# A change to a kernel

A Trainium2 kernel in raw Bass. Each change is traced through the code before it is run; then its result is given, and at the end why.

## The inputs

From the reference program:

~~~python
kernel_name = 'mk_seq_preln_d1_jaxref_r4_16c52b'
_drawn_inputs = setup_inputs
def setup_inputs(seed: int=0):
    np.random.seed(seed)
    _w = jnp.asarray
    def _L0_attn_setup():
        import jax, jax.numpy as jnp
        import numpy as np
        B, N, D = (2, 512, 256)
        H, DH = (16, 64)
        SOFTCLAMP = 50.0
        SCALE = DH ** (-0.5)
        key = jax.random.key(seed)
        ks = jax.random.split(key, 5)
        std = D ** (-0.5)
        return {'x': jax.random.normal(ks[0], (B, N, D), dtype=jnp.float32), 'Wq': jax.random.normal(ks[1], (H * DH, D), dtype=jnp.float32) * std, 'Wk': jax.random.normal(ks[2], (H * DH, D), dtype=jnp.float32) * std, 'Wv': jax.random.normal(ks[3], (H * DH, D), dtype=jnp.float32) * std, 'Wo': jax.random.normal(ks[4], (D, H * DH), dtype=jnp.float32) * std}
    _L0_attn_in = _L0_attn_setup()
    def _L0_ffn_setup():
        import jax, jax.numpy as jnp
        import numpy as np
        D, FF, E, K = (256, 256, 8, 2)
        B, S = (4, 256)
        def _gelu(x):
            return jax.nn.gelu(x, approximate=False)
        key = jax.random.key(seed)
        ks = jax.random.split(key, 12)
        s = 0.02
        return {'x': jax.random.normal(ks[0], (B, S, D), jnp.float32), 'gate_w': jax.random.normal(ks[1], (D, E), jnp.float32) * s, 'gate_b': jnp.zeros((E,), jnp.float32), 'sw1': jax.random.normal(ks[2], (D, FF), jnp.float32) * s, 'sb1': jnp.zeros((FF,), jnp.float32), 'sw2': jax.random.normal(ks[3], (FF, D), jnp.float32) * s, 'sb2': jnp.zeros((D,), jnp.float32), 'w1': jax.random.normal(ks[4], (E, D, FF), jnp.float32) * s, 'b1': jnp.zeros((E, FF), jnp.float32), 'w2': jax.random.normal(ks[5], (E, FF, D), jnp.float32) * s, 'b2': jnp.zeros((E, D), jnp.float32)}
    _L0_ffn_in = _L0_ffn_setup()
    _d = {'L0_attn_x': _L0_attn_in['x'], 'L0_attn_Wq': _L0_attn_in['Wq'], 'L0_attn_Wk': _L0_attn_in['Wk'], 'L0_attn_Wv': _L0_attn_in['Wv'], 'L0_attn_Wo': _L0_attn_in['Wo'], 'L0_ffn_gate_w': _L0_ffn_in['gate_w'], 'L0_ffn_gate_b': _L0_ffn_in['gate_b'], 'L0_ffn_sw1': _L0_ffn_in['sw1'], 'L0_ffn_sb1': _L0_ffn_in['sb1'], 'L0_ffn_sw2': _L0_ffn_in['sw2'], 'L0_ffn_sb2': _L0_ffn_in['sb2'], 'L0_ffn_w1': _L0_ffn_in['w1'], 'L0_ffn_b1': _L0_ffn_in['b1'], 'L0_ffn_w2': _L0_ffn_in['w2'], 'L0_ffn_b2': _L0_ffn_in['b2']}
    _x0 = _d['L0_attn_x']
    _d['L0_attn_x'] = jax.random.normal(jax.random.fold_in(jax.random.key(seed), 1), (16, 512, 256), dtype=_x0.dtype)
    del _x0
    return _d
def setup_inputs(seed=0):
    import zlib
    import numpy as np
    out = dict(_drawn_inputs(seed))
    spreads = {'L0_ffn_gate_b': (0.0, 0.521),
     'L0_ffn_sb1': (0.0, 0.536),
     'L0_ffn_sb2': (0.0, 0.1),
     'L0_ffn_b1': (0.0, 0.8),
     'L0_ffn_b2': (0.0, 0.332)}
    factors = {'L0_ffn_w1': 4.301, 'L0_ffn_w2': 4.011}
    for name, (base, spread) in spreads.items():
        noise = np.random.default_rng([zlib.crc32(name.encode()), seed]).standard_normal(out[name].shape)
        drawn = base * np.exp(spread * noise) if base else spread * noise
        out[name] = jnp.asarray(drawn.astype(out[name].dtype))
    for name, factor in factors.items():
        out[name] = (out[name] * factor).astype(out[name].dtype)
    return out
~~~

## The kernel

This version passes the check below. Parts that the changes do not touch are left out, as marked.

~~~python
from contextlib import ExitStack
import concourse.bass as bass
from concourse import mybir
F32 = mybir.dt.float32
F32R = mybir.dt.float32r
I32 = mybir.dt.int32
ALU = mybir.AluOpType
ACT = mybir.ActivationFunctionType
AX = mybir.AxisListType
P = 128
D = 256
DC = D // P
NSEQ, N = 16, 512
NT = N // P
TOKENS = NSEQ * N
H, DH = 16, 64
PAIRS = H // 2
# ... lines 18 to 23 left out
E = 8
K = 2
# ... lines 26 to 28 left out
RSQRT_GUESS = float(0x5F3759DF)
NEWTON = 3
LN_STEPS = 4 + 3 * NEWTON
SCORE_UNITS = [[(0, 0)], [(1, 0), (3, N - P)], [(2, 0)]]
UNIT_COLS = [N, N, N // 2]
REGION = TOKENS + P
IDLE_ROW = E * REGION
ROWS = IDLE_ROW + P
GOES_TO, WEIGHT = (D + 3, 0), (D + 2, 1)
TOKEN, BASE = 2, D + 4
FIRST, SECOND = slice(TOKEN, BASE + D), slice(0, TOKEN + D)
ROW = BASE + D
# ... lines 41 to 46 stand in the diff
        return [("scores", i, p, u) for u in UNIT_ORDER]
    units = [("turn1", 0, 0, 0), ("qk", 0, 0, 0)]
    for i in range(NSEQ):
        for p in range(PAIRS):
            units += scores(i, p)
            if p + 1 < PAIRS:
                units += [("qk", i, p + 1, 0)]
            elif i + 1 < NSEQ:
                units += [("qk", i + 1, 0, 0)]
            if i >= 1 and p in FFN_UNITS:
                units += [(kind, i - 1, 0, 0) for kind in FFN_UNITS[p]]
            if i + 1 < NSEQ and p == 6:
# ... lines 59 to 63 left out
    units += [(kind, NSEQ - 1, 0, 0) for kind in LAST_UNITS]
# ... lines 65 to 77 left out
def block_program(nc, x, wqT, wkT, wvT, woT, gate_w, gate_b_rows, w1s, w1, w2s, w2,
                  b1s_cols, bias_cols, out):
    first = nc.dram_tensor("first", (ROWS, FIRST_ROW), F32).ap()
    second = nc.dram_tensor("second", (ROWS, SECOND_ROW), F32).ap()
    base = nc.dram_tensor("base", (ROWS, D), F32).ap()
    with ExitStack() as ctx:
        def sb(name, shape, dt=F32, stack=ctx):
            return stack.enter_context(nc.sbuf_tensor(name, shape, dt))
        def ps(name, shape):
            return ctx.enter_context(nc.psum_tensor(name, shape, F32))
        def sem(name):
            return ctx.enter_context(nc.semaphore(name))
# ... lines 90 to 92 left out
        with ExitStack() as arena:
            w_e1 = [sb(f"w_e1{s}", [P, DC, E * FF], F32R, arena) for s in ("h", "l")]
            w_e2 = [sb(f"w_e2{s}", [P, FC, E * D], F32R, arena) for s in ("h", "l")]
        with ExitStack() as arena:
            sb("under_e1_raw", [P, DC, E * FF], F32, arena)
            raw_e1 = sb("raw_e1", [P, DC, E * FF], F32, arena)
            sb("under_e2_raw", [P, FC, E * D], F32, arena)
            raw_e2 = sb("raw_e2", [P, FC, E * D], F32, arena)
        with ExitStack() as arena:
            raw = {}
            for name, n in sizes.items():
                sb(f"under_{name}_raw", [P, n], F32, arena)
                raw[name] = sb(f"{name}_raw", [P, n], F32, arena)
        split = {name: [sb(f"{name}{s}", [P, n], F32R) for s in ("h", "l")] for name, n in sizes.items()}
        w_k, w_q, w_v = ([w[:, :].rearrange("p (c f) -> p c f", c=DC) for w in split[name]]
                         for name in ("w_k", "w_q", "w_v"))
        w_o = [w[:, :].rearrange("p (k d) -> p k d", k=PAIRS) for w in split["w_o"]]
        w_g = [w[:, 0:GATE + P] for w in split["w_1"]]
        w_1 = [w[:, GATE:].rearrange("p (c f) -> p c f", c=DC) for w in split["w_1"]]
        w_2 = [w[:, :].rearrange("p (c d) -> p c d", c=FC) for w in split["w_2"]]
        sb2_rows = sb("sb2_rows", [P, D], F32R)
# ... lines 114 to 121 stand in the diff
        token_ids = sb("token_ids", [P, NT], I32)
        tile_no = sb("tile_no", [P, 1])
        region = sb("region", [P, K, E])
        weights_at = sb("weights_at", [P, K, E])
        with ExitStack() as under:
            gelu = sb("gelu", [P, FC, N], F32, under)
        x2T = [sb(f"x2T{s}", [P, DC, N], F32R) for s in ("h", "l")]
        hT = [x2T[1], x2T[0]]
        row = sb("row", [P, NT, ROW])
# ... lines 131 to 141 left out
        logit = sb("logit", [P, NT, E])
        norm1 = sb("norm1", [P, NT, 1])
        prob8 = sb("prob8", [P, NT, E])
        greater = sb("greater", [P, NT, E, E])
        equal = sb("equal", [P, NT, E, E])
        rank = sb("rank", [P, NT, E])
        chosen = sb("chosen", [P, K, NT, E], F32R)
        place = sb("place", [P, K, NT, E])
        taken = sb("taken", [P, K, NT + 1, E])
# ... lines 151 to 168 stand in the diff
            xnT = [sb(f"xnT{s}", [P, DC, N], F32R, arena) for s in ("h", "l")]
            v = sb("v", [P, NT, HD], F32, arena)
            kT = sb("kT", [P, 2, N], F32R, arena)
            oT = [sb(f"oT{s}", [P, N], F32R, arena) for s in ("h", "l")]
            weighed = sb("weighed", [P, N], F32, arena)
            probs = [[sb(f"prob{k}{u}", [P, 2, UNIT_COLS[u]], F32, arena) for u in range(3)]
                     for k in reversed(range(PROBS))][::-1]
            key_sum = [sb(f"key_sum{k}", [P, 2, N - P], F32, arena) for k in range(2)]
            norm = sb("norm", [P, N], F32, arena)
            qT = sb("qT", [P, 2, N], F32R, arena)
            q_lo = sb("q_lo", [P, 2, N], F32R, arena)
        with ExitStack() as arena:
            xin = [sb(f"xin{k}", [P, ROW], F32, arena) for k in range(XIN)]
            xinT = [[sb(f"xinT{k}{s}", [P, DC, P], F32R, arena) for s in ("h", "l")] for k in range(2)]
# ... lines 183 to 188 stand in the diff
        acc = ps("acc", [P, 2, N])
        bank_o = ps("bank_o", [P, N])
        bank_d = ps("bank_d", [P, N])
        acc_tiles = acc[:, :, :].rearrange("p b (t d) -> p b t d", d=D)
        small_loaded = sem("small_loaded")
        hi_split = sem("hi_split")
        lo_split = sem("lo_split")
        v_split = sem("v_split")
        const_ready = sem("const_ready")
# ... lines 198 to 215 left out
        projected = sem("projected")
# ... lines 217 to 222 left out
        gate_exp = sem("gate_exp")
        gate_steps = sem("gate_steps")
        chosen_ready = sem("chosen_ready")
        h_steps = sem("h_steps")
        slot_steps = sem("slot_steps")
        first_sent = sem("first_sent")
        second_sent = sem("second_sent")
        e_hi = sem("e_hi")
        e_lo = sem("e_lo")
# ... lines 232 to 238 stand in the diff
        table_turned = sem("table_turned")
        cols_ready = sem("cols_ready")
        ones_copied = sem("ones_copied")
        lo_first = sem("lo_first")
        table_steps = sem("table_steps")
        table_ready = sem("table_ready")
        padded = sem("padded")
        xin_loaded = [sem(f"xin_loaded{k}") for k in range(XIN)]
        base_loaded = [sem(f"base_loaded{k}") for k in range(XIN)]
# ... lines 248 to 260 left out
        def cols(name, a, b, src):
            return raw[name][:, a:b].rearrange("p (a b) -> p a b", b=src.shape[2]), src
# ... lines 263 to 267 left out
            cols("w_1", 0, GATE, rows(gate_w)),
            cols("w_1", GATE, GATE + DC * FF, rows(w1s)),
            cols("w_2", 0, FC * D, rows(w2s)),
        ]
        loaded = [sem(f"loaded{k}") for k in range(len(loads))]
        parts = [("w_k", 0), ("w_q", 1), ("w_o", 3), ("w_1", 5), ("w_2", 6)]
        x_tiles = x.rearrange("s (t p) d -> s p t d", p=P)
        out_rows = out.rearrange("s n d -> (s n) d")
# ... lines 276 to 282 stand in the diff
        @block.sync
        def _(sp):
            sp.dma_start(x_next[:, :, :], x_tiles[0]).then_inc(xnext_loaded, 16)
            for k, (dst, src) in enumerate(loads):
                sp.dma_start(dst, src).then_inc(loaded[k], 16)
                if k == 3:
                    sp.dma_start(bias_raw[:, :], bias_cols).then_inc(small_loaded, 16)
                    sp.dma_start(b1s[:, :], b1s_cols).then_inc(small_loaded, 16)
                    sp.dma_start(gate_b[:, :], gate_b_rows).then_inc(small_loaded, 16)
            sp.wait_ge(pad_ready, 2)
            sp.dma_start(first[IDLE_ROW:ROWS, :], pad[:, FIRST]).then_inc(idle_padded, 16)
            sp.dma_start(second[IDLE_ROW:ROWS, :], pad[:, SECOND]).then_inc(idle_padded, 16)
            sp.dma_start(base[IDLE_ROW:ROWS, :], pad[:, BASE:]).then_inc(idle_padded, 16)
            sp.wait_ge(bias_split, 2)
            sp.wait_ge(const2_ready, 1)
            for m, part in enumerate(bias_part):
                for k in range(K):
                    sp.dma_start(b_rows[k * QD + m:k * QD + m + 1, :].bitcast(F32),
                                 part[:, k * BIAS:(k + 1) * BIAS].bitcast(F32)).then_inc(bias_placed, 16)
                sp.dma_start(sb2_rows[m:m + 1, :].bitcast(F32),
                             part[:, 2 * BIAS:].bitcast(F32)).then_inc(bias_placed, 16)
            for i in range(NSEQ):
                if i + 1 < NSEQ:
                    sp.wait_ge(ring_full, AT["turn1", i, 0, 0] + 1)
                    sp.dma_start(x_next[:, :, :], x_tiles[i + 1]).then_inc(xnext_loaded, 16)
                if i >= 1:
                    sp.wait_ge(residual_added, i)
                sp.dma_start(x_res[:, :, :], x_tiles[i]).then_inc(xres_loaded, 16)
            def load_experts(k, dst, src):
# ... lines 312 to 331 stand in the diff
            sp.wait_ge(table_ready, 1)
            def load_base(n):
                sp.dma_start(xin[n % XIN][:, BASE:],
                             base[bass.ds(tile_rows[n], P), :]).then_inc(base_loaded[n % XIN], 16)
            LAG = 2
            tile_rows = {}
            for n, (k, j) in enumerate(TILE):
                if j % BATCH == 0:
# ... lines 340 to 345 stand in the diff
                        sp.dma_start(base[bass.ds(row, P), :], pad[:, BASE:]).then_inc(later_padded, 16)
                if n == TILES:
                    sp.wait_ge(second_sent, NSEQ * NT * 16)
                    sp.wait_ge(later_padded, 16 * 2 * E)
                if n >= XIN:
                    sp.wait_ge(sent[(n - XIN) % YOUT], 16 * ((n - XIN) // YOUT + 1))
                at = xin[n % XIN]
                if k == 0:
                    sp.dma_start(at[:, FIRST], first[bass.ds(tile_rows[n], P), :]).then_inc(xin_loaded[n % XIN], 16)
                else:
                    sp.dma_start(at[:, SECOND],
                                 second[bass.ds(tile_rows[n], P), :]).then_inc(xin_loaded[n % XIN], 16)
                if n == TILES + LAG:
                    for m in range(YOUT):
                        sp.wait_ge(sent[m], 16 * len([t for t in range(TILES) if t % YOUT == m]))
                if n >= TILES + LAG:
                    load_base(n - LAG)
            for n in range(len(TILE) - LAG, len(TILE)):
                load_base(n)
            for m in range(YOUT):
                sp.wait_ge(sent[m], 16 * len([t for t in range(len(TILE)) if t % YOUT == m]))
# ... lines 367 to 373 stand in the diff
            def finish_pad():
                nc.gpsimd.iota(pad[:, GOES_TO[0]:GOES_TO[0] + 1].bitcast(I32), [[0, 1]], base=NOWHERE,
                               channel_multiplier=0)
                nc.gpsimd.iota(pad[:, GOES_TO[1]:GOES_TO[1] + 1].bitcast(I32), [[0, 1]], base=NOWHERE,
                               channel_multiplier=0).then_inc(pad_ready, 1)
            clear_pad()
            nc.gpsimd.memset(lower[:, :, :], 1.0)
            nc.gpsimd.memset(q_lo[:, :, :].bitcast(F32), 0.0)
# ... lines 382 to 385 left out
            nc.gpsimd.affine_select(out=lower[:, :, :], in_=lower[:, :, :], compare_op=ALU.is_gt, fill=0.0,
# ... lines 387 to 390 left out
            nc.gpsimd.iota(tile_no[:, :], [[0, 1]], base=0, channel_multiplier=1,
                           allow_small_or_imprecise_dtypes=True)
            nc.gpsimd.iota(region[:, :, :], [[0, K], [REGION, E]], base=0, channel_multiplier=0,
                           allow_small_or_imprecise_dtypes=True)
            nc.gpsimd.iota(weights_at[:, :, :], [[0, K], [D, E]], base=0, channel_multiplier=0,
                           allow_small_or_imprecise_dtypes=True)
            pool.wait_ge(pad_ready, 1)
            finish_pad()
            nc.gpsimd.memset(b_rows[:, :].bitcast(F32), 0.0)
            for k in range(K):
                nc.gpsimd.memset(bias_of[k][:, :].bitcast(F32), 0.0).then_inc(zeroed, 1)
            pool.wait_ge(zeroed, K)
            for k in range(K):
                nc.gpsimd.memset(bias_of[k][k * QD:(k + 1) * QD, :].bitcast(F32), 1.0).then_inc(zeroed, 1)
            pool.wait_ge(zeroed, 2 * K)
            nc.gpsimd.iota(taken[:, :, 0, :], [[0, K], [REGION, E]], base=0, channel_multiplier=0,
                           allow_small_or_imprecise_dtypes=True).then_inc(const2_ready, 1)
            def send_second(i):
                pool.wait_ge(x2n_ready, i + 1)
                pool.wait_ge(slot_steps, (i + 1) * SLOT_STEPS)
                for t in range(NT):
                    nc.gpsimd.indirect_dma_start(
                        out=second[:, :], out_offset=bass.IndirectOffsetOnAxis(ap=slot_ids[:, 1, t:t + 1], axis=0),
                        in_=row[:, t, SECOND], in_offset=None, bounds_check=IDLE_ROW - 1,
                        oob_is_err=False).then_inc(second_sent, 16)
            def send_first(i):
                pool.wait_ge(slot_steps, (i + 1) * SLOT_STEPS)
                pool.wait_ge(dve_emptied, EMPTIED[AT["out", i, 0, 0]][1])
                for t in range(NT):
                    nc.gpsimd.indirect_dma_start(
                        out=first[:, :], out_offset=bass.IndirectOffsetOnAxis(ap=slot_ids[:, 0, t:t + 1], axis=0),
                        in_=row[:, t, FIRST], in_offset=None, bounds_check=IDLE_ROW - 1,
# ... lines 423 to 433 left out
            def sum_keys(i, p):
# ... lines 435 to 440 left out
                nc.gpsimd.tensor_tensor(sums[:, :, :], t0[:, :, P:N], t13[:, :, 0:N - P],
                                        ALU.add).then_inc(sum_steps, 1)
                pool.wait_ge(sum_steps, 3 * g + 1)
                nc.gpsimd.tensor_tensor(sums[:, :, P:], sums[:, :, P:], t2[:, :, :],
                                        ALU.add).then_inc(sum_steps, 1)
                pool.wait_ge(sum_steps, 3 * g + 2)
                nc.gpsimd.tensor_tensor(sums[:, :, 2 * P:], sums[:, :, 2 * P:],
                                        t13[:, :, N - P:], ALU.add).then_inc(sum_steps, 1)
# ... lines 449 to 451 left out
            nc.gpsimd.tensor_tensor(split["w_v"][1][:, :], raw["w_v"][:, :], split["w_v"][0][:, :].bitcast(F32),
                                    ALU.subtract).then_inc(v_split, 1)
            pool.wait_ge(const_ready, 2)
            pool.wait_ge(v_split, 2)
            for i in range(NSEQ):
                for p in range(PAIRS):
                    mask(i, p)
                    sum_keys(i, p)
                    if p == 1 and i >= 2:
# ... lines 461 to 469 stand in the diff
                pool.wait_ge(y_ready, n + 1)
                goes = xin[n % XIN][:, GOES_TO[k]:GOES_TO[k] + 1].bitcast(I32)
                if k == 0:
                    nc.gpsimd.indirect_dma_start(
                        out=base[:, :], out_offset=bass.IndirectOffsetOnAxis(ap=goes, axis=0),
                        in_=y_out[n % YOUT][:, :], in_offset=None, bounds_check=IDLE_ROW - 1,
                        oob_is_err=False).then_inc(sent[n % YOUT], 16)
                else:
                    nc.gpsimd.indirect_dma_start(
                        out=out_rows, out_offset=bass.IndirectOffsetOnAxis(ap=goes, axis=0),
                        in_=y_out[n % YOUT][:, :], in_offset=None, bounds_check=TOKENS - 1,
                        oob_is_err=False).then_inc(sent[n % YOUT], 16)
        @block.scalar
        def _(act):
# ... lines 484 to 527 left out
            def hidden_gelu(i):
# ... lines 529 to 532 left out
                nc.scalar.activation(table_call[:, :], ones[:, 0:1], ACT.Exp)
# ... lines 534 to 536 left out
            def split_experts(part):
                src = (raw_e1, raw_e2)[part]
                dst = (w_e1, w_e2)[part][0]
                act.wait_ge(experts_loaded[part], 16 * DC)
# ... lines 541 to 548 left out
            for i in range(NSEQ):
                for p in range(PAIRS):
# ... lines 551 to 559 left out
                    def meanwhile():
                        if p == 4 and i >= 1:
                            copy_x2_hi(i - 1)
                        if p == 6 and i + 1 < NSEQ:
# ... lines 564 to 566 left out
                    elif i + 1 < NSEQ:
# ... lines 568 to 579 left out
            act.wait_ge(ring_full, AT["qk", NSEQ - 1, PAIRS - 1, 0] + 1)
            split_experts(0)
            copy_x2_hi(NSEQ - 1)
            act.wait_ge(projected, NSEQ * PAIRS)
            exp_gate(NSEQ - 1)
            hidden_gelu(NSEQ - 1)
# ... lines 586 to 615 left out
        def _(dve):
            def split_lo(k):
                name, _ = parts[k]
                dve.wait_ge(hi_split, k + 1)
                nc.vector.tensor_tensor(split[name][1][:, :], raw[name][:, :],
                                        split[name][0][:, :].bitcast(F32), ALU.subtract).then_inc(lo_split, 1)
            def split_lo_part(k, part):
                name, _ = parts[k]
                dve.wait_ge(hi_split, k + 1)
                hi, lo, src = (w[:, :].rearrange("p (c f) -> p c f", c=DC)[:, :, part]
                               for w in (split[name][0], split[name][1], raw[name]))
                return nc.vector.tensor_tensor(lo, src, hi.bitcast(F32), ALU.subtract)
# ... lines 628 to 631 left out
            def layernorm_guess(which, i):
# ... lines 633 to 639 left out
                nc.vector.tensor_scalar(b["var_eps"][:, :, :], variance, EPS, None, ALU.add)
                nc.vector.tensor_scalar(b["minus_half"][:, :, :], variance, EPS, -0.5, ALU.add,
                                        ALU.mult).then_inc(done, 1)
                dve.wait_ge(done, steps + 3)
                nc.vector.tensor_scalar(b["rstd"][:, :, :].bitcast(I32), b["var_eps"][:, :, :].bitcast(I32), -0.5,
                                        RSQRT_GUESS, ALU.mult, ALU.add).then_inc(done, 1)
            def layernorm_newton(which, i):
                b, steps, done = ln[which], i * LN_STEPS, ln_steps[which]
                rstd, newton = b["rstd"][:, :, :], b["newton"][:, :, :]
                for k in range(NEWTON):
                    dve.wait_ge(done, steps + (4 + 3 * k))
                    nc.vector.tensor_tensor(newton, rstd, rstd, ALU.mult).then_inc(done, 1)
                    dve.wait_ge(done, steps + (5 + 3 * k))
                    nc.vector.tensor_tensor(newton, newton, b["minus_half"][:, :, :], ALU.mult).then_inc(done, 1)
                    dve.wait_ge(done, steps + (6 + 3 * k))
                    nc.vector.scalar_tensor_tensor(rstd, newton, 1.5, rstd, ALU.add, ALU.mult).then_inc(done, 1)
            def layernorm_apply(which, i, dst, src, ready):
                b = ln[which]
                dve.wait_ge(ln_steps[which], (i + 1) * LN_STEPS)
                for t in range(NT):
                    last = nc.vector.tensor_scalar(dst[:, t, :], src[:, t, :], b["mean_var"][:, t, 0:1],
                                                   b["rstd"][:, t, :], ALU.subtract, ALU.mult)
                last.then_inc(ready, 1)
            def empty_turned1(i):
                slot = ring[AT["turn1", i, 0, 0] % 2]
                dve.wait_ge(xn_hi, i + 1)
                nc.vector.tensor_tensor(xnT[1][:, :, :], slot[:, :, :], xnT[0][:, :, :].bitcast(F32),
                                        ALU.subtract).then_inc(dve_emptied, 1)
            def empty_turned2(i):
                slot = ring[AT["turn2", i, 0, 0] % 2]
                dve.wait_ge(x2_hi, i + 1)
                nc.vector.tensor_tensor(x2T[1][:, :, :], slot[:, :, :], x2T[0][:, :, :].bitcast(F32),
                                        ALU.subtract).then_inc(dve_emptied, 1)
            def empty_qk(i, p):
                slot, done = ring[AT["qk", i, p, 0] % 2], 3 * (i * PAIRS + p)
                dve.wait_ge(qk_hi, done + 1)
                for h, r in enumerate(head_rows):
                    last = nc.vector.tensor_tensor(kT[head_rows[1 - h], h, :], slot[r, 1, :],
                                                   kT[r, h, :].bitcast(F32), ALU.subtract)
                last.then_inc(k_lo, 1)
                dve.wait_ge(qk_hi, done + 2)
                for h, r in enumerate(head_rows):
                    last = nc.vector.tensor_tensor(q_lo[r, h, :], slot[r, 0, :], qT[r, h, :].bitcast(F32),
                                                   ALU.subtract)
# ... lines 684 to 690 left out
            def weigh_values(i, c, inverted_before=False):
# ... lines 692 to 699 left out
                nc.vector.tensor_tensor(weighed[:, :], bank_o[:, :], norm[:, :], ALU.mult).then_inc(o_steps, 1)
            def split_values(i, c):
                g = i * PAIRS + c
                dve.wait_ge(o_steps, 3 * g + 1)
                if g >= 1:
                    dve.wait_ge(projected, g)
                nc.vector.tensor_copy(oT[0][:, :], weighed[:, :]).then_inc(o_steps, 1)
                dve.wait_ge(o_steps, 3 * g + 2)
                nc.vector.tensor_tensor(oT[1][:, :], weighed[:, :], oT[0][:, :].bitcast(F32),
                                        ALU.subtract).then_inc(o_steps, 1)
            stream = row[:, :, BASE:]
            def add_attention(i):
                dve.wait_ge(xres_loaded, 16 * (i + 1))
                dve.wait_ge(projected, (i + 1) * PAIRS)
                if i >= 1:
                    dve.wait_ge(first_sent, i * NT * 16)
                for k in range(2):
                    last = nc.vector.tensor_tensor(stream[:, 2 * k:2 * k + 2, :], x_res[:, 2 * k:2 * k + 2, :],
                                                   acc_tiles[:, k, :, :], ALU.add)
# ... lines 719 to 725 left out
            def empty_gate(i):
                n = AT["gate", i, 0, 0]
                dve.wait_ge(ring_full, n + 1)
                nc.vector.tensor_scalar(gateT[:, :], ring[n % 2][0:E, 0, :], gate_b[:, :], None,
                                        ALU.add).then_inc(dve_emptied, 1)
            def split_hidden(i):
# ... lines 732 to 734 left out
                nc.vector.tensor_tensor(hT[1][:, :, :], gelu[:, :, :], hT[0][:, :, :].bitcast(F32),
                                        ALU.subtract).then_inc(h_steps, 1)
            GATE_STEPS = 8
            def empty_logits(i):
# ... lines 739 to 741 left out
                nc.vector.tensor_reduce(norm1[:, :, :], gates, AX.X, ALU.max).then_inc(gate_steps, 1)
                dve.wait_ge(gate_steps, i * GATE_STEPS + 1)
                nc.vector.tensor_tensor(logit[:, :, :], gates, norm1[:, :, :].to_broadcast([P, NT, E]),
                                        ALU.subtract).then_inc(dve_emptied, 1)
            def choose(i):
                step = [1]
                def then(ins):
                    step[0] += 1
                    ins.then_inc(gate_steps, 1)
                    dve.wait_ge(gate_steps, i * GATE_STEPS + step[0])
                dve.wait_ge(gate_exp, i + 1)
                then(nc.vector.tensor_reduce(norm1[:, :, :], logit[:, :, :], AX.X, ALU.add))
                then(nc.vector.reciprocal(norm1[:, :, :], norm1[:, :, :]))
                then(nc.vector.tensor_tensor(prob8[:, :, :], logit[:, :, :],
                                             norm1[:, :, :].to_broadcast([P, NT, E]), ALU.mult))
                shape = [P, NT, E, E]
                other = prob8[:, :, None, :].to_broadcast(shape)
                own = prob8[:, :, :, None].to_broadcast(shape)
                nc.vector.tensor_tensor(greater[:, :, :, :], other, own, ALU.is_gt)
                then(nc.vector.tensor_tensor(equal[:, :, :, :], other, own, ALU.is_equal))
                then(nc.vector.tensor_tensor(equal[:, :, :, :], equal[:, :, :, :],
                                             lower[:, None, :, :].to_broadcast(shape), ALU.mult))
                then(nc.vector.tensor_tensor(greater[:, :, :, :], greater[:, :, :, :], equal[:, :, :, :],
                                             ALU.add))
                then(nc.vector.tensor_reduce(rank[:, :, :], greater[:, :, :, :], AX.X, ALU.add))
                assert step[0] == GATE_STEPS
                for k in range(K):
                    last = nc.vector.tensor_scalar(chosen[:, k, :, :], rank[:, :, :], float(k), None, ALU.is_equal)
                last.then_inc(chosen_ready, 1)
            def empty_pos(i):
                n = AT["pos", i, 0, 0]
                slot = ring[n % 2]
                ahead = slot[:, 0, 0:K * NT * E].rearrange("p (k t e) -> p k t e", k=K, t=NT)
                totals = slot[:, 1, 0:K * NT * E].rearrange("p (k t e) -> p k t e", k=K, t=NT)
# ... lines 776 to 778 left out
            def place_tokens(i):
                step = [0]
                def then(ins):
                    step[0] += 1
                    ins.then_inc(slot_steps, 1)
                    dve.wait_ge(slot_steps, i * SLOT_STEPS + step[0])
                dve.wait_ge(dve_emptied, EMPTIED[AT["pos", i, 0, 0]][1])
                for t in range(NT):
                    then(nc.vector.tensor_tensor(taken[:, :, t + 1, :], taken[:, :, t, :], totals_of[:, :, t, :],
# ... lines 788 to 795 stand in the diff
                                             chosen[:, :, :, :].bitcast(F32), ALU.mult))
                then(nc.vector.tensor_reduce(slots[:, :, :, :], place[:, :, :, :], AX.X, ALU.add))
                if i >= 1:
                    dve.wait_ge(second_sent, i * NT * 16)
                nc.vector.tensor_copy(slot_ids[:, :, :], slots[:, :, :, 0])
                nc.vector.tensor_copy(row[:, :, GOES_TO[0]:GOES_TO[0] + 1].bitcast(I32), slots[:, 1, :, :])
                then(nc.vector.tensor_tensor(place[:, :, :, :], chosen[:, :, :, :].bitcast(F32),
                                             prob8[:, None, :, :].to_broadcast([P, K, NT, E]), ALU.mult))
                nc.vector.tensor_scalar(row[:, :, GOES_TO[1]:GOES_TO[1] + 1].bitcast(I32), token_ids[:, :, None],
                                        float(i * N), None, ALU.add)
                nc.vector.tensor_reduce(row[:, :, WEIGHT[0]:WEIGHT[0] + 1], place[:, 0, :, :], AX.X, ALU.add)
                then(nc.vector.tensor_reduce(row[:, :, WEIGHT[1]:WEIGHT[1] + 1], place[:, 1, :, :], AX.X, ALU.add))
                assert step[0] == SLOT_STEPS
            def add_shared(i):
# ... lines 810 to 812 left out
                for k in range(2):
                    last = nc.vector.tensor_tensor(stream[:, 2 * k:2 * k + 2, :], stream[:, 2 * k:2 * k + 2, :],
                                                   slot[:, k, :, :], ALU.add)
# ... lines 816 to 821 left out
            for k in range(2):
                split_lo_part(k, slice(0, P)).then_inc(lo_first, 1)
            empty_turned1(0)
            empty_qk(0, 0)
            for k in range(2):
                split_lo_part(k, slice(P, HD)).then_inc(lo_split, 1)
            dve.wait_ge(small_loaded, 16 * 3)
            nc.vector.tensor_copy(bias_part[0][:, :], bias_raw[:, :]).then_inc(bias_split, 1)
            dve.wait_ge(bias_split, 1)
# ... lines 831 to 836 stand in the diff
                    chunk = (i, p - 3) if p >= 3 else (i - 1, p + 5)
                    if p == 2 or chunk[0] < 0:
# ... lines 839 to 844 stand in the diff
                        place_tokens(i - 2)
                    if p == 1 and i >= 1:
                        split_values(*chunk)
                    if p == 2 and i >= 1:
                        split_values(i - 1, PAIRS - 1)
                    if p == 3 and i >= 1:
                        layernorm_guess(2, i - 1)
                        layernorm_newton(2, i - 1)
# ... lines 853 to 857 left out
                    elif i + 1 < NSEQ:
# ... lines 859 to 863 left out
                    if p == 6 and i + 1 < NSEQ:
                        empty_turned1(i + 1)
                    if p == 7 and i >= 1:
                        empty_pos(i - 1)
                        if i + 1 == NSEQ:
# ... lines 869 to 876 left out
                    if p == 1 and i + 1 < NSEQ:
# ... lines 878 to 886 left out
            def split_experts_lo(k, pieces):
                src, dst = (raw_e1, raw_e2)[k], (w_e1, w_e2)[k]
                for n in pieces:
                    c, half = n // 2, slice(n % 2 * E * FF // 2, (n % 2 + 1) * E * FF // 2)
                    dve.wait_ge(e_hi, 4 * k + n + 1)
                    nc.vector.tensor_tensor(dst[1][:, c, half], src[:, c, half],
                                            dst[0][:, c, half].bitcast(F32), ALU.subtract).then_inc(e_lo, 1)
            last_i = NSEQ - 1
# ... lines 895 to 907 left out
            empty_logits(last_i)
            choose(last_i)
            split_hidden(last_i)
            empty_pos(last_i)
            place_tokens(last_i)
            add_shared(last_i)
            step = [0]
            def then(ins):
# ... lines 916 to 941 stand in the diff
            then(nc.vector.tensor_tensor(looked_up[:, 0, :, :], looked_up[:, 0, :, :], looked_up[:, 2, :, :],
                                         ALU.add))
            nc.vector.tensor_scalar(table_cols[:, 0, :], looked_up[:, 0, :, 0], float(IDLE_ROW), None,
                                    ALU.add).then_inc(cols_ready, 1)
            dve.wait_ge(table_turned, 1)
            nc.vector.tensor_copy(table[:, :], bank_o[0:2 * K, 0:P]).then_inc(table_ready, 1)
            split_experts_lo(0, range(3, 4))
            split_experts_lo(1, range(4))
            def in_low(n):
                dve.wait_ge(in_hi, n + 1)
                bank = (bank_o, bank_d)[n % 2]
                nc.vector.tensor_tensor(xinT[n % 2][1][:, :, :], bank[:, 0:D].rearrange("p (c t) -> p c t", c=DC),
                                        xinT[n % 2][0][:, :, :].bitcast(F32), ALU.subtract).then_inc(in_lo, 1)
            def act_low(n):
                dve.wait_ge(act_hi, n + 1)
                nc.vector.tensor_tensor(actT[n % 2][1][:, :, :],
                                        ring[1][:, n % 2, 0:FF].rearrange("p (c t) -> p c t", c=FC),
                                        actT[n % 2][0][:, :, :].bitcast(F32), ALU.subtract).then_inc(act_lo, 1)
            def weigh(n):
# ... lines 961 to 967 left out
                nc.vector.scalar_tensor_tensor(y_out[n % YOUT][:, :], acc[:, n % 2, 0:D],
                                               tokens[:, WEIGHT[k]:WEIGHT[k] + 1], tokens[:, BASE:], ALU.mult, ALU.add).then_inc(y_ready, 1)
# ... lines 970 to 980 left out
        def _(pe):
# ... lines 982 to 1072 left out
            def denominators(i, quad):
# ... lines 1074 to 1077 left out
                for h in range(QUAD):
                    pe.matmul(bank_d[h * QD:(h + 1) * QD, 0:P], ones[:, 0:QD],
                              probs[(2 * quad + h // 2) % PROBS][0][:, h % 2, 0:P], start=True, stop=True)
                pe.wait_ge(sum_steps, 3 * (2 * g + 1) + 3)
                for h in range(QUAD):
                    last = pe.matmul(bank_d[h * QD:(h + 1) * QD, P:N], ones[:, 0:QD],
# ... lines 1084 to 1100 left out
            def project_out(i, p):
# ... lines 1102 to 1105 left out
                token_product(acc_tiles, [oT], [[w[:, p, :] for w in w_o]], p == 0, p == PAIRS - 1,
                              (o_steps, 3 * g + 3)).then_inc(projected, 1)
# ... lines 1108 to 1130 left out
            def shared_out(i):
# ... lines 1132 to 1136 left out
                for t in range(NT):
                    last = pe.matmul(slot[:, t // 2, t % 2, :], ones_r[:, :], sb2_rows[:, :], start=False,
                                     stop=t % 2 == 1)
                last.then_inc(ring_full, 1)
            def count_earlier(i):
# ... lines 1142 to 1144 left out
                pe.matmul(slot[:, 0, 0:K * NT * E], earlier[:, :], flags, start=True, stop=True)
                pe.matmul(slot[:, 1, 0:K * NT * E], ones_r[:, :], flags, start=True, stop=True).then_inc(ring_full, 1)
# ... lines 1147 to 1152 left out
            for i in range(NSEQ):
                for p in range(PAIRS):
# ... lines 1155 to 1164 left out
                    elif i + 1 < NSEQ:
# ... lines 1166 to 1172 left out
                    if i + 1 < NSEQ and p == 6:
# ... lines 1174 to 1197 left out
            i = NSEQ - 1
# ... lines 1199 to 1212 left out
            pe.transpose(bank_o[0:2 * K, 0:P], table_cols[:, :, :].rearrange("p a k -> p (a k)"),
# ... lines 1214 to 1223 left out
            def expert_product(dst, tokens, weights, layer, at, lo_ready):
                for c in range(DC):
                    pe.matmul(dst, tokens[0][:, c, :], weights[0][:, c, bass.ds(at, D)], start=c == 0, stop=False)
                    pe.matmul(dst, tokens[0][:, c, :], weights[1][:, c, bass.ds(at, D)], start=False, stop=False)
                pe.matmul(dst, bias_of[layer][:, :], b_rows[:, bass.ds(at, D)], start=False, stop=False)
                pe.wait_ge(*lo_ready)
                for c in range(DC):
                    last = pe.matmul(dst, tokens[1][:, c, :], weights[0][:, c, bass.ds(at, D)], start=False,
# ... lines 1232 to 1234 left out
            def load_weights_of(n):
                k, j = TILE[n]
                starts_at = nc.values_load_multi_w_load_instructions(
                    table[K + k:K + k + 1, j:j + BATCH], engines=(mybir.EngineType.PE,), min_val=0,
                    max_val=(E - 1) * D,
# ... lines 1240 to 1281 left out
def kernel(L0_attn_x, L0_attn_Wq, L0_attn_Wk, L0_attn_Wv, L0_attn_Wo, L0_ffn_gate_w, L0_ffn_gate_b,
# ... lines 1283 to 1306 left out
    args = [nc.dram_tensor(f"in_{k}", a.shape, mybir.dt.from_np(a.dtype), kind="ExternalInput").ap()
            for k, a in arrays.items()]
    out = nc.dram_tensor(_OUT, (NSEQ, N, D), F32, kind="ExternalOutput").ap()
# ... lines 1310 to 1312 left out
~~~

## The check

Each version is built for the chip and then run in the instruction-level simulator with its race detector on. The run must end, and the outputs must be finite and agree with the reference within bounds. A version can fail by a data race, a semaphore race, a deadlock, NaN or inf, wrong values, a read of memory that it has not written, or a refusal by the build. The simulator fills memory that was never written with NaN and refuses most reads of bytes that still belong to an earlier tile.

## Change 1, to the kernel above

~~~diff
--- before.py
+++ after.py
@@ -41,6 +41,7 @@
 FIRST_ROW, SECOND_ROW = D + 2 + D, TOKEN + D
 NOWHERE = 1 << 20
 TILES = TOKENS // P + E - 1
+FULL = TOKENS // P - E + 1
 XIN, YOUT, BATCH = 12, 4, 8
 def ring_plan():
     def scores(i, p):
@@ -114,8 +115,8 @@
         b1s = sb("b1s", [P, FC])
         gate_b = sb("gate_b", [E, 1])
         ident = sb("ident", [P, P])
+        ones = sb("ones", [P, P])
         ones_r = sb("ones_r", [P, P], F32R)
-        ones = ones_r[:, :].bitcast(F32)
         bias_of = [sb(f"bias_of{k}", [P, P], F32R) for k in (1, 2)]
         earlier = sb("earlier", [P, P], F32R)
         lower = sb("lower", [P, E, E])
@@ -151,18 +152,17 @@
         totals_of = sb("totals_of", [P, K, NT, E])
         slots = sb("slots", [P, K, NT, 1])
         slot_ids = sb("slot_ids", [P, K, NT], I32)
-        tiles_of = sb("tiles_of", [P, K, E])
-        starts = sb("starts", [P, K, E])
-        ends = sb("ends", [P, K, E])
-        before = equal[:, 0:K, :, :]
-        mine = sb("mine", [P, K, E])
-        found = sb("found", [P, 3, K, E])
+        waiting = sb("waiting", [P, K, E])
+        tiles_of = sb("tiles_of", [P, K, 2, E])
+        starts = sb("starts", [P, K, 2, E])
+        ends = sb("ends", [P, K, 2, E])
+        before = equal[:, 0:2 * K, :, :]
+        mine = sb("mine", [P, K, 2, E])
+        found = sb("found", [P, 3, K, 2, E])
         looked_up = sb("looked_up", [P, 3, K, 1])
         table_cols = sb("table_cols", [P, 2, K])
         table = sb("table", [2 * K, P], I32)
-        early_at = sb("early_at", [P, E], I32)
         pad_at = sb("pad_at", [P, K, E], I32)
-        pad = sb("pad", [P, ROW])
         with ExitStack() as arena:
             x_next = sb("x_next", [P, NT, D], F32, arena)
             x_res = sb("x_res", [P, NT, D], F32, arena)
@@ -183,6 +183,7 @@
             act_out = [sb(f"act_out{k}", [P, FF], F32, arena) for k in range(2)]
             actT = [[sb(f"actT{k}{s}", [P, FC, P], F32R, arena) for s in ("h", "l")] for k in range(2)]
             y_out = [sb(f"y_out{k}", [P, D], F32, arena) for k in range(YOUT)]
+            pad = sb("pad", [P, ROW], F32, arena)
         head_rows = [slice(0, DH), slice(DH, P)]
         earlier_f = norm[:, 0:P]
         ring = [ps(f"ring{k}", [P, 2, N]) for k in range(2)]
@@ -232,7 +233,6 @@
         bias_split = sem("bias_split")
         bias_placed = sem("bias_placed")
         pad_ready = sem("pad_ready")
-        early_known = sem("early_known")
         pad_known = sem("pad_known")
         idle_padded = sem("idle_padded")
         later_padded = sem("later_padded")
@@ -276,7 +276,6 @@
         def tile_list():
             return [(k, j) for k in range(K) for j in range(TILES)]
         TILE = tile_list()
-        EARLY = 2 * NT + 1
         LATER_SPLIT = {2: 2, 3: 3, 4: 4}
         SLOT_STEPS = NT + 5
         block = ctx.enter_context(nc.Block())
@@ -312,20 +311,16 @@
                 for c in range(DC):
                     sp.dma_start(dst[:, c, :].rearrange("p (e f) -> p e f", e=E),
                                  src.rearrange("e (c p) f -> c p e f", p=P)[c]).then_inc(experts_loaded[k], 16)
-            def rows_from(where, cells, most=IDLE_ROW):
+            def rows_from(where, cells):
                 return nc.values_load_multi_w_load_instructions(
-                    where, engines=(mybir.EngineType.SP,), min_val=0, max_val=most,
+                    where, engines=(mybir.EngineType.SP,), min_val=0, max_val=IDLE_ROW,
                     skip_runtime_bounds_check_because="counts of at most 8192 tokens in a region, or the idle block")[1]
-            sp.wait_ge(early_known, 1)
-            early_rows = rows_from(early_at[0:1, :], E, IDLE_ROW - EARLY * P)
-            for b in range(EARLY):
-                for e in range(E):
-                    sp.dma_start(first[b * P:, :][bass.ds(early_rows[e], P), :], pad[:, FIRST]).then_inc(padded, 16)
             sp.wait_ge(ring_full, AT["qk", NSEQ - 1, PAIRS - 1, 0] + 1)
             load_experts(0, raw_e1, w1)
             sp.wait_ge(projected, NSEQ * PAIRS)
             load_experts(1, raw_e2, w2)
             sp.wait_ge(pad_known, 1)
+            sp.wait_ge(pad_ready, 4)
             pad_rows = rows_from(pad_at[0:1, :, :].rearrange("p k e -> p (k e)"), K * E)
             sp.wait_ge(first_sent, NSEQ * NT * 16)
             sp.wait_ge(idle_padded, 16 * 3)
@@ -340,6 +335,10 @@
                     loaded_rows = rows_from(table[k:k + 1, j:j + BATCH], BATCH)
                     tile_rows.update({n + m: row for m, row in enumerate(loaded_rows) if j + m < TILES})
                 if n == XIN:
+                    for e in range(E):
+                        sp.dma_start(first[bass.ds(pad_rows[e], P), :], pad[:, FIRST]).then_inc(padded, 16)
+                if n == FULL:
+                    sp.wait_ge(padded, 16 * E)
                     for e in range(E):
                         row = pad_rows[E + e]
                         sp.dma_start(second[bass.ds(row, P), :], pad[:, SECOND]).then_inc(later_padded, 16)
@@ -367,7 +366,7 @@
         @block.gpsimd
         def _(pool):
             nc.gpsimd.memset(ident[:, :], 0.0)
-            nc.gpsimd.memset(ones, 1.0)
+            nc.gpsimd.memset(ones[:, :], 1.0)
             nc.gpsimd.memset(earlier_f, 1.0)
             def clear_pad():
                 nc.gpsimd.memset(pad[:, :], 0.0).then_inc(pad_ready, 1)
@@ -461,9 +460,12 @@
                         send_first(i - 2)
                     if p == 2 and i >= 2:
                         send_second(i - 2)
-            pool.wait_ge(padded, 16 * E * EARLY)
             send_first(NSEQ - 2)
             send_second(NSEQ - 2)
+            pool.wait_ge(projected, NSEQ * PAIRS)
+            clear_pad()
+            pool.wait_ge(pad_ready, 3)
+            finish_pad()
             send_first(NSEQ - 1)
             send_second(NSEQ - 1)
             for n, (k, j) in enumerate(TILE):
@@ -788,8 +790,6 @@
                                                  ALU.add))
                 then(nc.vector.tensor_tensor(place[:, :, :, :], place[:, :, :, :], taken[:, :, 0:NT, :], ALU.add))
                 nc.vector.tensor_copy(taken[:, :, 0, :], taken[:, :, NT, :])
-                if i + 3 == NSEQ:
-                    nc.vector.tensor_copy(early_at[:, :], taken[:, 0, NT, :]).then_inc(early_known, 1)
                 if i + 1 == NSEQ:
                     nc.vector.tensor_copy(pad_at[:, :, :], taken[:, :, NT, :]).then_inc(pad_known, 1)
                 then(nc.vector.tensor_tensor(place[:, :, :, :], place[:, :, :, :],
@@ -831,6 +831,7 @@
             nc.vector.tensor_tensor(bias_part[1][:, :], bias_raw[:, :], bias_part[0][:, :].bitcast(F32),
                                     ALU.subtract).then_inc(bias_split, 1)
             dve.wait_ge(const2_ready, 1)
+            nc.vector.tensor_copy(ones_r[:, :], ones[:, :])
             nc.vector.tensor_copy(earlier[:, :], earlier_f).then_inc(ones_copied, 1)
             for i in range(NSEQ):
                 for p in range(PAIRS):
@@ -839,6 +840,8 @@
                         chunk = None
                     if i >= 1 and p == 6:
                         empty_logits(i - 1)
+                    if i == 0 and p == 3:
+                        dve.wait_ge(idle_padded, 16 * 3)
                     if chunk is not None:
                         weigh_values(*chunk)
                     if p == 0 and i >= 2:
@@ -916,26 +919,38 @@
                 step[0] += 1
                 ins.then_inc(table_steps, 1)
                 dve.wait_ge(table_steps, step[0])
-            waiting = taken[:, :, 0, :]
-            then(nc.vector.tensor_tensor(tiles_of[:, :, :], waiting, region[:, :, :], ALU.subtract))
-            then(nc.vector.tensor_scalar(tiles_of[:, :, :], tiles_of[:, :, :], 1.0 / P,
-                                         (P - 1.0) / P - 0.5 + 0.5 / P, ALU.mult, ALU.add))
-            then(nc.vector.tensor_scalar(tiles_of[:, :, :], tiles_of[:, :, :], 2.0 ** 23, None, ALU.add))
-            then(nc.vector.tensor_scalar(tiles_of[:, :, :], tiles_of[:, :, :], 2.0 ** 23, None, ALU.subtract))
-            shape = [P, K, E, E]
-            then(nc.vector.tensor_tensor(before, lower[:, None, :, :].to_broadcast(shape),
-                                         tiles_of[:, :, None, :].to_broadcast(shape), ALU.mult))
-            then(nc.vector.tensor_reduce(starts[:, :, :, None], before, AX.X, ALU.add))
-            then(nc.vector.tensor_tensor(ends[:, :, :], starts[:, :, :], tiles_of[:, :, :], ALU.add))
-            nc.vector.tensor_scalar(mine[:, :, :], ends[:, :, :], tile_no[:, :], None, ALU.is_le)
-            then(nc.vector.tensor_scalar(found[:, 2, :, :], starts[:, :, :], tile_no[:, :], None, ALU.is_le))
-            nc.vector.tensor_scalar(starts[:, :, :], starts[:, :, :], -float(P), -float(IDLE_ROW), ALU.mult,
+            full, part = (tiles_of[:, :, m, :] for m in range(2))
+            groups = [P, K * 2, E, E]
+            then(nc.vector.tensor_tensor(waiting[:, :, :], taken[:, :, 0, :], region[:, :, :], ALU.subtract))
+            nc.vector.tensor_scalar(full, waiting[:, :, :], 1.0 / P, -0.5 + 0.5 / P, ALU.mult, ALU.add)
+            then(nc.vector.tensor_scalar(part, waiting[:, :, :], 1.0 / P, (P - 1.0) / P - 0.5 + 0.5 / P,
+                                         ALU.mult, ALU.add))
+            then(nc.vector.tensor_scalar(tiles_of[:, :, :, :], tiles_of[:, :, :, :], 2.0 ** 23, None, ALU.add))
+            then(nc.vector.tensor_scalar(tiles_of[:, :, :, :], tiles_of[:, :, :, :], 2.0 ** 23, None, ALU.subtract))
+            then(nc.vector.tensor_tensor(part, part, full, ALU.subtract))
+            then(nc.vector.tensor_tensor(before, lower[:, None, :, :].to_broadcast(groups),
+                                         tiles_of[:, :, :, :].rearrange("p k m e -> p (k m) e")[:, :, None, :]
+                                         .to_broadcast(groups), ALU.mult))
+            then(nc.vector.tensor_reduce(starts[:, :, :, :].rearrange("p k m e -> p (k m) e")[:, :, :, None], before,
+                                         AX.X, ALU.add))
+            then(nc.vector.tensor_tensor(ends[:, :, :, :], starts[:, :, :, :], tiles_of[:, :, :, :], ALU.add))
+            all_full = ends[:, :, 0, E - 1:E].to_broadcast([P, K, E])
+            nc.vector.tensor_tensor(starts[:, :, 1, :], starts[:, :, 1, :], all_full, ALU.add)
+            then(nc.vector.tensor_tensor(ends[:, :, 1, :], ends[:, :, 1, :], all_full, ALU.add))
+            nc.vector.tensor_scalar(mine[:, :, :, :], ends[:, :, :, :], tile_no[:, :], None, ALU.is_le)
+            then(nc.vector.tensor_scalar(found[:, 2, :, :, :], starts[:, :, :, :], tile_no[:, :], None, ALU.is_le))
+            nc.vector.tensor_scalar(starts[:, :, :, :], starts[:, :, :, :], -float(P), -float(IDLE_ROW), ALU.mult,
                                     ALU.add)
-            then(nc.vector.tensor_tensor(found[:, 2, :, :], found[:, 2, :, :], mine[:, :, :], ALU.subtract))
-            then(nc.vector.tensor_tensor(starts[:, :, :], starts[:, :, :], region[:, :, :], ALU.add))
-            nc.vector.tensor_tensor(found[:, 0, :, :], found[:, 2, :, :], starts[:, :, :], ALU.mult)
-            then(nc.vector.tensor_tensor(found[:, 1, :, :], found[:, 2, :, :], weights_at[:, :, :], ALU.mult))
-            then(nc.vector.tensor_reduce(looked_up[:, :, :, :], found[:, :, :, :], AX.X, ALU.add))
+            then(nc.vector.tensor_tensor(found[:, 2, :, :, :], found[:, 2, :, :, :], mine[:, :, :, :], ALU.subtract))
+            then(nc.vector.tensor_tensor(starts[:, :, :, :], starts[:, :, :, :],
+                                         region[:, :, None, :].to_broadcast([P, K, 2, E]), ALU.add))
+            then(nc.vector.scalar_tensor_tensor(starts[:, :, 1, :], full, float(P), starts[:, :, 1, :], ALU.mult,
+                                                ALU.add))
+            nc.vector.tensor_tensor(found[:, 0, :, :, :], found[:, 2, :, :, :], starts[:, :, :, :], ALU.mult)
+            then(nc.vector.tensor_tensor(found[:, 1, :, :, :], found[:, 2, :, :, :],
+                                         weights_at[:, :, None, :].to_broadcast([P, K, 2, E]), ALU.mult))
+            then(nc.vector.tensor_reduce(looked_up[:, :, :, :], found[:, :, :, :, :].rearrange("p n k m e -> p n k (m e)"),
+                                         AX.X, ALU.add))
             nc.vector.tensor_copy(table_cols[:, 1, :], looked_up[:, 1, :, 0])
             then(nc.vector.tensor_scalar(looked_up[:, 2, :, :], looked_up[:, 2, :, :], tile_no[:, :], float(P),
                                          ALU.mult, ALU.mult))
~~~

### Trace

**1. The hunks, in order.**
- Constants: `FULL = TOKENS // P - E + 1` = 64 - 8 + 1 = 57, with `TILES` = 71.
- `ones` gets its own [P, P] F32 tensor, and `ones_r` stays F32R.
- `tiles_of`, `starts`, `ends`, `mine` and `found` gain an axis of 2 (full, part). `waiting` is new, `before` takes four slices of `equal`, and `early_at` goes.
- `pad` moves to the end of the `xin` arena.
- `early_known` and `EARLY` go.
- SP: the early pads of `first` go. `pad_ready` 4 is waited, `first` is padded at n = 12, and `second` and `base` at n = 57 after `padded` 128.
- Pool: `ones` memset. The `padded` wait becomes `projected` 128, then a second clear and finish of `pad`.
- DVE: the `early_at` copy goes. A copy to `ones_r` and a wait on `idle_padded` 48 are added. The table is computed over two groups.

**2. Where does `pad` land, and who shares the bytes?** In its arena, `xin` takes 12 * 2064 = 24768 B, `xinT` 4096, `act_out` 2048, `actT` 4096 and `y_out` 4096. So `pad` is at about 39104..41168. In the attention arena: `x_next` and `x_res` end at 8192, `xnT` at 16384, `v` at 32768, `kT` at 36864, `oT` at 40960 and `weighed` at 43008. `pad` therefore overlaps `oT[1]` and `weighed`. Rounding each `xin` up by 16 B keeps it in those two.

**3. First life of `pad`.** Pool writes it and SP's three idle DMAs read it. The first DVE write of `weighed` is `weigh_values(0, 0)` at i = 0, p = 3. `dve.wait_ge(idle_padded, 16 * 3)` stands just above it, and `split_values` comes later. Ordered.

**4. Second life.** Pool waits `projected` 128. The last project_out read `oT` after `o_steps`, which follows DVE's last read of `weighed`. `clear_pad()` raises `pad_ready` to 3, the wait on 3 precedes the iotas, and `finish_pad()` gives 4. SP waits 4 before any pad DMA. The idle reads precede through DVE's wait. No race here.

**5. Can the new Pool wait hang?** DVE's `add_attention(15)` needs `first_sent` 15 * 64, and `send_first(14)` stands before the `projected` wait. `place_tokens(15)` needs `second_sent` 960, also sent before it. SP's experts and `pad_ready` wait need nothing from Pool's later sends. The removed `padded` wait guarded early pads that no longer exist. No cycle shows in the printed lines.

**6. `ones` and `ones_r`.** The memset of `ones` precedes `const2_ready`, which DVE awaits before the copy. The next DVE copy increments `ones_copied`. The Vector queue is strict FIFO, as the Trainium skill's "PSUM — Partial Sum Buffer" says. PE's wait on `ones_copied` is left out. `ones[:, 0:QD]` is valid on the tensor.

**7. Space and shapes.** The fixed area loses 2064 + 32 B and gains 512 + 64 + 4 * 64 + 192 B. The second arena grows to about 41 KB, less than the attention arena. `equal` has NT = 4 slices and `before` takes 4. SP holds 16 pad rows and 8 tile rows in registers; the register count is not given.

**8. Is 57 a sound bound?** The sum of floors is at least (8192 - 8 * 127) / 128 = 56.06, so at least 57 full tiles. If the table lists full tiles first, n = 0..56 read only rows below each count, while the pads write from the count on. Sound, if the table is right.

**9. Does the rounding give floor and ceiling?** The old ceiling for w = 0 is -0.496 + 0.992 = 0.496. Adding 2^23 rounds to 2^23, giving 0. The argument is never negative. The new floor is w / 128 - 0.5 + 1/256. For w = 128 it is 0.504, giving 1; for w = 127 it is 0.496, giving 0. For w = 0 it is -0.496. `tiles_of + 2.0 ** 23` then lies below 2^23, where fp32 spacing is 0.5. The nearest value is 2^23 - 0.5, and subtracting 2^23 leaves `full` = -0.5. For w up to 31 the argument is below -0.25 and the same happens. From w = 32 on the result is 0 (31: 0.242 - 0.496 = -0.254; 32: -0.246).

**10. Is -0.5 harmless?** Take expert 0 with w = 0 and expert 1 with 1000. Expert 0 has start 0 and end -0.5, so it matches no tile. Expert 1 has `full` = 7, start -0.5 and end 6.5. `found` is 1 for t = 0..6, but the row is region + (t + 0.5) * 128, 64 rows too far. Rows 0..63 are in no full tile. Placing the small expert last does not help: `all_full` drops by 0.5, so partial tiles begin at F - 0.5 and are also 64 rows off. A missed row of k = 1 means an `out` row that no scatter writes. Full tiles can also run beyond the count, into rows not yet padded.

**11. Can a count below 32 occur?** Gate weights have std 0.02 over 256 features. If the gate input is normalised, as `x2n_ready` and layernorm 2 suggest (the reference is left out), logits spread by about 0.32. The gate bias is drawn with spread 0.521 over eight experts, so lowest and highest typically differ by about 1.5. The lowest expert must then beat a maximum near 0.9 from about -0.74, some 4 sigma off: a token or none of 8192. Counts below 32 are likely, though the actual draw cannot be computed here. If all 16 counts reach 32, the table is exact.

**12. Rest of the table.** `starts[:, :, 1, :]` gets `full * P` before `found[:, 0]`, each step closed by `then`. Flattening (m e) sums both groups. `looked_up[2]` still counts the match once. Apart from the negative rounding the arithmetic holds.

**13. Weighing.** The moved `pad` is closed by the `idle_padded` and `projected` waits. The open fault is the floor for a group with fewer than 32 tokens, which the bias draw makes probable. Its certain result is token rows that no tile covers, so unwritten output rows stay NaN. A race between an overrunning tile read and the n = 12 pads is possible but depends on the counts. The forecast is NaN in the output, with a real chance of a pass if the draw keeps every group at 32 or more.

Verdict before the run: it produces NaN or inf (chance of passing: 42 in 100).

### Result

The version read memory that it had not written, or went out of bounds.

~~~text
OOBError: RegAP byte_offset=4279177216 out of bounds for memref first with byte size max_offset=137110528
~~~

## Trying a fix

Steps 9 and 10 name it. 2^32 - 4279177216 is 7680 rows of 2056 B, so `first` is read at row -7680 = -REGION + 5 * P, likely from half-tile offsets making groups overlap with opposite signs. The floor must be clamped at 0 before `part` and the prefix sums use it.

~~~diff
--- before.py
+++ after.py
@@ -927,5 +927,6 @@
                                          ALU.mult, ALU.add))
             then(nc.vector.tensor_scalar(tiles_of[:, :, :, :], tiles_of[:, :, :, :], 2.0 ** 23, None, ALU.add))
-            then(nc.vector.tensor_scalar(tiles_of[:, :, :, :], tiles_of[:, :, :, :], 2.0 ** 23, None, ALU.subtract))
+            then(nc.vector.tensor_scalar(tiles_of[:, :, :, :], tiles_of[:, :, :, :], 2.0 ** 23, 0.0, ALU.subtract,
+                                         ALU.max))
             then(nc.vector.tensor_tensor(part, part, full, ALU.subtract))
             then(nc.vector.tensor_tensor(before, lower[:, None, :, :].to_broadcast(groups),
~~~

Every -0.5 becomes 0, while the other floors and the ceilings are already nonnegative integers. All starts and ends are then integers, each tile matches at most one group, and at least 57 full tiles come first. No instruction, semaphore count or byte is added. What remains open is a fault behind the stop, such as a race between the pads and the tile loads or over the shared bytes of `pad`; the printed waits cover both, so a pass is likely. Chance of passing: 85 in 100.

The patched version passed the check.

The pass confirms the clamp: `full` can no longer be negative, so every start and end is an integer. It cures the fault and gives up no part of the change and no overlap. Not the only place, as "must be clamped" suggests: a rounding constant whose spacing is 1 on both sides would also do. No other printed rounding takes a negative argument. Which groups met at row -7680 was not shown. The patched version was not run on a chip.

## Why change 1 failed

The deciding rule is fp32 spacing, arithmetic on the code: just below 2^23 it is 0.5. Before the change only the ceiling was rounded, whose argument starts at 0.496. Of two small groups the second can run from x - 0.5 to x - 1, also with larger groups between them, and `found[:, 2]` is -1 at tile x - 1.

A chip would be harmed too (not run): the DMA address is wrong, and the Trainium skill, "Debugging Trainium Hangs", names invalid addresses as a cause of DMA aborts.

The trace in hindsight. The forecast named NaN in the output; the run stopped earlier, on an out-of-bounds address, though the root was found. Step 9 decided it, and it recounts correctly.

Step 13 is false where it says "Its certain result is token rows that no tile covers, so unwritten output rows stay NaN". A load from `first`, in the k = 0 tiles, ended the run before any output row could decide it.

Step 10 tried one small group only, and two are needed for a negative match. Step 12's single match is right only as the net of +1, -1, +1.

Step 11 rested on the left-out reference and an estimate; the negative row bears out that small counts occur. Step 6 left PE's wait open. The patched version's pass supports the `pad` ordering of steps 3 to 5.

To carry over. When a magic-constant rounding written for non-negative values is reused with a negative offset, evaluate it at the smallest count, where adding 2^23 rounds to halves, and follow two such counts, adjacent or not, through the interval table to the address.
